# A change to a kernel

A Trainium2 kernel in raw Bass for eight cores. Each change is traced through the code before it is run; then its result is given, and at the end why.

## The inputs

From the reference program:

~~~python
kernel_name = 'mk_sandwich_d1_jaxref_1024_4cd6b0'
def setup_inputs(seed: int = 0):
    np.random.seed(seed)
    _w = jnp.asarray
    def _L0_attn_setup():
        import jax, jax.numpy as jnp
        import numpy as np
        B, N, QD = (4, 4096, 1024)
        HEADS, DIM_HEAD = (8, 64)
        HID = HEADS * DIM_HEAD
        SCALE = DIM_HEAD ** (-0.5)
        key = jax.random.key(seed)
        ks = jax.random.split(key, 6)
        s_in = 1.0 / np.sqrt(QD)
        s_h = 1.0 / np.sqrt(HID)
        return {'x': jax.random.normal(ks[0], (B, N, QD), dtype=jnp.float32), 'Wq': jax.random.uniform(ks[1], (QD, HID), jnp.float32, -s_in, s_in), 'Wk': jax.random.uniform(ks[2], (QD, HID), jnp.float32, -s_in, s_in), 'Wv': jax.random.uniform(ks[3], (QD, HID), jnp.float32, -s_in, s_in), 'Wo': jax.random.uniform(ks[4], (HID, QD), jnp.float32, -s_h, s_h), 'bo': jax.random.uniform(ks[5], (QD,), jnp.float32, -s_h, s_h)}
    _L0_attn_in = _L0_attn_setup()
    def _L0_ffn_setup():
        import jax, jax.numpy as jnp
        import numpy as np
        TOP_K = 2
        key = jax.random.key(seed)
        ks = jax.random.split(key, 8)
        B, S, D = (2, 2048, 1024)
        N_r, N_s = (16, 2)
        u = jax.random.normal(ks[0], (B, S, D), dtype=jnp.float32)
        centroids = jax.random.normal(ks[1], (N_r, D), dtype=jnp.float32)
        expert_biases = jnp.zeros((N_r,), dtype=jnp.float32)
        Wr = jax.random.normal(ks[2], (N_r, D, D), dtype=jnp.float32) * (1.0 / np.sqrt(D))
        br = jax.random.normal(ks[3], (N_r, D), dtype=jnp.float32) * 0.01
        Ws = jax.random.normal(ks[4], (N_s, D, D), dtype=jnp.float32) * (1.0 / np.sqrt(D))
        bs = jax.random.normal(ks[5], (N_s, D), dtype=jnp.float32) * 0.01
        return {'u': u, 'centroids': centroids, 'expert_biases': expert_biases, 'Wr': Wr, 'br': br, 'Ws': Ws, 'bs': bs}
    _L0_ffn_in = _L0_ffn_setup()
    _d = {
        "L0_attn_x": _L0_attn_in["x"],
        "L0_attn_Wq": _L0_attn_in["Wq"],
        "L0_attn_Wk": _L0_attn_in["Wk"],
        "L0_attn_Wv": _L0_attn_in["Wv"],
        "L0_attn_Wo": _L0_attn_in["Wo"],
        "L0_attn_bo": _L0_attn_in["bo"],
        "L0_ffn_centroids": _L0_ffn_in["centroids"],
        "L0_ffn_expert_biases": _L0_ffn_in["expert_biases"],
        "L0_ffn_Wr": _L0_ffn_in["Wr"],
        "L0_ffn_br": _L0_ffn_in["br"],
        "L0_ffn_Ws": _L0_ffn_in["Ws"],
        "L0_ffn_bs": _L0_ffn_in["bs"],
    }
    _x0 = _d["L0_attn_x"]
    _d["L0_attn_x"] = jax.random.normal(jax.random.fold_in(jax.random.key(seed), 1), (8, 4096, 1024), dtype=_x0.dtype)
    del _x0
    return _d
~~~

## The kernel

This version passes the check below. Parts that the changes do not touch are left out, as marked.

~~~python
from contextlib import contextmanager
import numpy as np
import ml_dtypes
import concourse.bass as bass
import concourse.mybir as mybir
from concourse.bass_utils import run_bass_kernel_spmd
F32 = mybir.dt.float32
BF16 = mybir.dt.bfloat16
U32 = mybir.dt.uint32
I32 = mybir.dt.int32
AF = mybir.ActivationFunctionType
ALU = mybir.AluOpType
AX = mybir.AxisListType
N_CORES = 8
NTOK = 4096
D = 1024
P = 128
NT = NTOK // P
# ... lines 19 to 23 left out
NE = 16
NSH = 2
EPS = 1e-5
CAP = NTOK // P
SURE = 2 * NTOK // P
NSLOT = 2 * NTOK // P + NE - 1
# ... lines 30 to 38 left out
class Queues:
    def __init__(self):
# ... lines 41 to 43 left out
        self.sem = {}
        self.seen = {}
# ... lines 46 to 48 left out
    def put(self, eng, key, fn, chan=None, n=1):
        chan, step = (chan, 16 * n) if chan else (eng, 1)
        self.count[chan] = self.count.get(chan, 0) + step
        assert key not in self.token, key
        self.token[key] = (chan, self.count[chan])
        self.lists[eng].append((fn, chan, step))
    def wait(self, e, *key):
        chan, value = self.token[key]
        mark = (self.now, chan)
        if self.seen.get(mark, 0) < value:
            self.seen[mark] = value
            e.wait_ge(self.sem[chan], value)
    def emit(self, eng, e):
        self.now = eng
        for fn, chan, step in self.lists[eng]:
# ... lines 64 to 66 left out
            if chan != eng:
                for one in done:
                    one.then_inc(self.sem[chan], 16)
            else:
                if done is not None:
                    done.then_inc(self.sem[chan], 1)
@contextmanager
def from_table(nc, e, prefix, tab, row, cols):
    first = nc.next_id()
    regs = [e.alloc_register(f"row{row}_{c}_{first}") for c, _ in cols]
    for reg, (c, _) in zip(regs, cols):
        e.reg_load(reg, tab[row:row + 1, c:c + 1])
    yield [(reg, e.snap(reg, donate=True).with_bounds(min_val=0, max_val=m)) for reg, (_, m) in zip(regs, cols)]
    for reg in regs:
        e.free_register(reg)
    for n in range(first, nc.next_id()):
        try:
            tmp = nc.lookup_reg(f"{prefix}_tmp_{n}")
        except ValueError:
            continue
        e.free_register(bass.RegisterHandle(name=tmp.name, engine=tmp.engine))
def build_nc():
    nc = bass.Bass("TRN2", target_bir_lowering=False)
# ... lines 90 to 110 left out
    yr = internal("yr", [NSLOT * P, D], F32)
    gtd = internal("gtd", [NE + NSH, NTOK], BF16)
    size = 212736
    base, _ = nc.bump_sbuf(size, "left", align_bytes=128)
    AT = nc.alloc_sbuf_tensor_at
    def at(name, shape, dt, off):
        return AT(name, shape, dt, offset=base + off)
    XH = 0
    WB = 131072
    V8 = WB + 3 * 16384
    CN = V8 + 8192
    xh = [at(f"xh{t}", [P, D], F32, XH + t * 4096) for t in range(NT)]
# ... lines 123 to 144 left out
    pos = const("pos", [P, 2 * NT], U32)
    gate = const("gate", [P, 2 * NT], F32)
    cA = const("cA", [P, NT], F32)
    nm2 = const("nm2", [P, NT], F32)
    rs2 = const("rs2", [P, NT], F32)
    nr2 = const("nr2", [P, NT], F32)
    eall = const("eall", [P, 2 * NT], F32)
    zidx = const("zidx", [P, NE + 1], U32)
    tabi = const("tabi", [P, 8], I32)
    bn = [const(f"bn{i}", [P, 12], F32) for i in range(2)]
    ag = [const(f"ag{i}", [P, 8], F32) for i in range(2)]
    lv = [const(f"lv{i}", [P, 4], F32) for i in range(2)]
    rs = [const(f"rs{i}", [P, 4], F32) for i in range(2)]
    nmk = [const(f"nmk{i}", [P, 4], F32) for i in range(2)]
    gmk = const("gmk", [P, 4], F32)
    dmk = const("dmk", [P, 4], F32)
    alk = const("alk", [P, 4], F32)
    sgk = [const(f"sgk{i}", [P, 4], F32) for i in range(2)]
    ssb = const("ssb", [P, 4], F32)
    nqm = [const(f"nqm{i}", [P, 8], F32) for i in range(2)]
    qsm = [const(f"qsm{i}", [P, 8], F32) for i in range(2)]
    rq = [const(f"rq{i}", [P, 8], F32) for i in range(2)]
    fb = [const(f"fb{i}", [P, 4], F32) for i in range(2)]
    sml = [const(f"sml{i}", [P, 16], F32) for i in range(2)]
    RO = cur[0]
    s4 = const("s4", [P, 64], F32)
    mx = const("mx", [P, 32], F32)
    mi = const("mi", [P, 32], U32)
    d4 = const("d4", [P, 68], F32)
    e4 = const("e4", [P, 68], F32)
    mf = const("mf", [P, 8], F32)
    oh = [const(f"oh{i}", [P, 64], F32) for i in range(2)]
    Mc = const("Mc", [P, 80], BF16)
    M4 = const("M4", [P, 64], BF16)
    rt1 = const("rt1", [P, 64], F32)
    rt2 = const("rt2", [P, 64], F32)
    Gb = const("Gb", [P, 64], BF16)
    assert cur[0] - RO >= 2 * D
    sm4 = const("sm4", [P, 4], F32)
    posf = const("posf", [P, 8], F32)
    TM = (cur[0] + 127) // 128 * 128
    assert TM + 17408 <= size, TM
    OV = RES * 4096
    xr = [at(f"xr{i}", [P, D], F32, OV + i * 4096) for i in range(4)]
    hT = [at(f"hT{i}", [P, 8 * 512], BF16, OV + 16384 + i * 8192) for i in range(2)]
    hb = [at(f"hb{i}", [P, D], BF16, OV + 32768 + i * 2048) for i in range(2)]
    ekT = [at(f"ekT{c}", [P, 512], BF16, OV + 36864 + c * 1024) for c in range(4)]
    ek = [at(f"ek{i}", [P, 1024], BF16, OV + 40960 + i * 2048) for i in range(2)]
    vb = [at(f"vb{i}", [P, 512], BF16, OV + 45056 + i * 1024) for i in range(4)]
    wqb = at("wqb", [P, 8 * HID], BF16, WB + 16384)
    wkb = at("wkb", [P, 8 * HID], BF16, WB + 24576)
    wob = at("wob", [P, 4 * D], BF16, WB + 24576)
    wvb = at("wvb", [P, 8 * HID], BF16, V8)
    Mb = at("Mb", [P, 4 * D], BF16, V8)
    qs = [at(f"qs{i}", [P, HID], F32, TM + i * 2048) for i in range(2)]
    qe = [at(f"qe{i}", [P, HID], F32, TM + 4096 + i * 2048) for i in range(2)]
    qn = [at(f"qn{i}", [P, HID], BF16, TM + 8192 + i * 1024) for i in range(2)]
    Esb = at("Esb", [P, 512], F32, TM + 10240)
    ctx = at("ctx", [P, 512], BF16, TM + 12288)
    ctxT = at("ctxT", [P, 512], BF16, TM + 13312)
    bo3 = at("bo3", [P, D], BF16, TM + 14336)
    bof = at("bof", [P, D], F32, WB + 32768)
    wsa = at("wsa", [P, D], F32, OV + 49152)
    wsb = at("wsb", [P, D], F32, OV + 53248)
    wsc = at("wsc", [P, D], BF16, OV + 57344)
    stg = [at(f"stg{i}", [P, QTR], BF16, OV + 59392 + i * 4096) for i in range(4)]
    qT = [at(f"qT{t}", [P, HID], BF16, WB + (t * 1024 if t < 16 else 32768 + (t - 16) * 1024))
          for t in range(NT)]
    ub = [at(f"ub{i}", [P, D], BF16, (WB + 16384 if i < 8 else TM + 4096 - 16384) + i * 2048) for i in range(NU)]
    uT = [at(f"uT{i}", [P, D], BF16, TM + i * 2048) for i in range(2)]
    gts = at("gts", [NE, 512], BF16, TM + 16384)
    ypos = at("ypos", [P, 2 * NT], U32, TM + 16384)
    yf = at("yf", [P, 2 * NT], F32, TM + 16640)
    zero = at("zero", [P, D], BF16, TM + 14336)
    wfull = at("wfull", [P, 3 * WSZ], BF16, WB)
    xs = [at(f"xs{i}", [P, D], BF16, V8 + i * 2048) for i in range(4)]
    xsT = [at(f"xsT{i}", [P, D], BF16, TM + i * 2048) for i in range(2)]
    ro = [at(f"ro{i}", [P, D], F32, TM + 4096 + i * 4096) for i in range(3)]
    rr = [at(f"rr{i}", [P, D], F32, WB + i * 4096) for i in range(5)]
    zo = [at(f"zo{i}", [P, D], F32, WB + 20480 + i * 4096) for i in range(2)]
# ... lines 225 to 231 stand in the diff
    pa = [PA(f"pa{i}", [P, 1024], F32) for i in range(2)]
    pm = [pa[0][:, 0:512], pa[0][:, 512:1024], pa[1][:, 0:512], pa[1][:, 512:1024]]
    pT = [PA(f"pT{i}", [P, 1024], BF16) for i in range(2)]
    pkf = PA("pkf", [P, 1024], F32)
    pK = [pkf[:, i * 512:(i + 1) * 512].bitcast(BF16) for i in range(2)]
    n16p = pkf[:, NB % 2 * 512 + 128:NB % 2 * 512 + 144]
    last_row = []
    Q = Queues()
    put, wait = Q.put, Q.wait
    class Ring:
        def __init__(self, n):
            self.n, self.users, self.rel = n, {}, []
        def take(self, key, release):
            k = len(self.rel)
            prev = self.rel[k - self.n] if k >= self.n else None
            self.rel.append(release)
            self.users[key] = (k % self.n, prev)
        def bank(self, key):
            return self.users[key][0]
        def free(self, e, key):
            prev = self.users[key][1]
            if prev is not None:
                wait(e, *prev)
    rT = Ring(2)
    rM = Ring(4)
    def setup():
        put("S", ("sq",), lambda e: [e.dma_start(out=sq[:], in_=sq_in[:])], "d_sq")
        for t in range(8):
            X(t)
        def v0(e):
            e.memset(epsc[:], EPS)
            e.memset(ones16[:], 1.0)
            e.memset(Mc[:], 0.0)
            return e.memset(ctx[:], 0.0)
        put("V", ("set",), v0)
        put("G", ("wk",), lambda e: (wait(e, "X", 0), [e.dma_start(out=wkb[:], in_=wk[:])])[-1], "d_wk")
        put("G", ("wv",), lambda e: (wait(e, "X", 3), [e.dma_start(out=wvb[:], in_=wv[:])])[-1], "d_wv")
        put("G", ("wq",), lambda e: (wait(e, "wk"), [e.dma_start(out=wqb[:], in_=wq[:])])[-1], "d_wq")
    def tables_in(g):
        if g == 1:
            put("S", ("bof",), lambda e: [e.dma_start(out=bof[:], in_=bo[:])], "d_bof")
            put("S", ("cst",), lambda e: [e.dma_start(out=cst[:], in_=cst_in[:])], "d_cst")
            put("S", ("ebr",), lambda e: [e.dma_start(out=ebr[:], in_=ebi[:])], "d_ebr")
            put("G", ("ct",), lambda e: [e.dma_start(out=ct[:], in_=cen[:])], "d_ct")
        if g == 2:
            B3()
            half_rows()
    def xt(t):
        return xh[t] if t < RES else xr[t % 4]
    def X(t):
        def f(e):
            if t >= RES + 4:
                wait(e, "H", t - 4)
            if t >= 8:
                wait(e, "X", t - 8)
            if t == 4:
                wait(e, "wk")
            return [e.dma_start(out=xt(t)[:], in_=xin[t * P:(t + 1) * P, :])]
        put("S", ("X", t), f, f"d_x{t % 8}")
    def ST(t):
        g, i = divmod(t, 4)
        def f(e):
            wait(e, "X", t)
            if g >= 2:
                wait(e, "RS", g - 2)
            b = bn[t % 2]
            e.bn_stats(b[:, 0:6], xt(t)[:, 0:512])
            e.bn_stats(b[:, 6:12], xt(t)[:, 512:1024])
            e.drain()
            return e.bn_aggr(ag[g % 2][:, 2 * i:2 * i + 2], b[:, 0:12])
        put("V", ("ST", t), f)
    def RS(g):
        def f(e):
            wait(e, "ST", 4 * g + 3)
            if g >= 2:
                wait(e, "H", 4 * g - 5)
            if g == 0:
                wait(e, "set")
            a = ag[g % 2][:].rearrange("p (i c) -> p i c", c=2)
            e.activation(lv[g % 2][:].rearrange("p (i c) -> p i c", c=1), a[:, :, 1:2], AF.Ln, bias=epsc[:])
# ... lines 312 to 314 left out
    def H(t):
        g, i = divmod(t, 4)
        def f(e):
            wait(e, "RS", g)
            if t >= 2:
                wait(e, "TH", t - 2)
# ... lines 321 to 323 left out
    def TH(t):
        key = ("TH", t)
        rT.take(key, ("EH", t))
        def f(e):
            wait(e, "H", t)
            if t == 0:
                wait(e, "sq")
            rT.free(e, key)
            b = pT[rT.bank(key)]
            for k in range(8):
                m = e.transpose(b[:, k * P:(k + 1) * P], hb[t % 2][:, k * P:(k + 1) * P], eye)
            return m
        put("P", key, f)
    def EH(t):
        g, i = divmod(t, 4)
        def f(e):
            wait(e, "TH", t)
            if g >= 2:
                wait(e, "Q", 4 * (g - 2) + 3)
            o = hT[g % 2][:].rearrange("p (k n) -> p k n", k=8)[:, :, i * P:(i + 1) * P]
            return e.copy(o, pT[rT.bank(("TH", t))][:].rearrange("p (k n) -> p k n", k=8))
        put("A", ("EH", t), f)
    def K(g, c):
        key = ("K", g, c)
        rM.take(key, ("KE", g, c))
        def f(e):
            wait(e, "EH", 4 * g + 3)
# ... lines 351 to 371 left out
    def KE(g, c):
        def f(e):
# ... lines 374 to 376 left out
            if g >= 2:
                wait(e, "EU", g - 2)
# ... lines 379 to 398 left out
    def V(t):
# ... lines 400 to 402 left out
        def f(e):
            wait(e, "EH", t)
# ... lines 405 to 419 left out
    def E(g):
        key = ("E", g)
        rM.take(key, ("EU", g))
# ... lines 423 to 433 left out
    def AL(g):
        put("V", ("DK", g), lambda e: (wait(e, "EU", g - 1), wait(e, "AL", g - 1) if g > 1 else 0, e.drain(),
                                       e.tensor_tensor(dmk[:], nmk[g % 2][:], nmk[(g - 1) % 2][:], ALU.subtract))[-1])
        def f(e):
            wait(e, "DK", g)
            wait(e, "EU", g - 1)
            return e.activation(alk[:], dmk[:], AF.Exp)
        put("A", ("AL", g), f)
    def EU(g):
        def f(e):
            wait(e, "E", g)
            b = pm[rM.bank(("E", g))]
            wait(e, "KE", g, 3)
            if g == 0:
                e.tensor_copy(ssb[:], sgk[0][:])
                return e.tensor_copy(Esb[:], b)
            wait(e, "AL", g)
            if g == NG - 1:
                for c in range(4):
                    for h in range(2):
                        r = slice(h * DH, (h + 1) * DH)
                        k = slice(c * P + h * DH, c * P + (h + 1) * DH)
                        e.scalar_tensor_tensor(ctx[r, k], Esb[r, k], alk[r, c:c + 1], b[r, k], ALU.mult, ALU.add)
                return e.tensor_tensor(ssb[:], ssb[:], alk[:], ALU.mult)
            e.tensor_tensor(ssb[:], ssb[:], alk[:], ALU.mult)
            for c in range(4):
                e.scalar_tensor_tensor(Esb[:, c * P:(c + 1) * P], Esb[:, c * P:(c + 1) * P], alk[:, c:c + 1],
                                       b[:, c * P:(c + 1) * P], ALU.mult, ALU.add)
            e.drain()
            return e.tensor_tensor(ssb[:], ssb[:], sgk[g % 2][:], ALU.add)
        put("V", ("EU", g), f)
    def QQ(t):
        g, i = divmod(t, 4)
        key = ("Q", t)
# ... lines 468 to 481 left out
    def QS(t):
        def f(e):
            wait(e, "Q", t)
            if t >= 2:
                wait(e, "QE", t - 2)
            b = pm[rM.bank(("Q", t))]
# ... lines 488 to 529 left out
    def WSL(k):
# ... lines 531 to 534 left out
        put("S", ("WSA", k), la, "d_wsa", 2)
# ... lines 536 to 542 left out
    def WSO(k):
# ... lines 544 to 546 left out
        put("S", ("WSO", k), st, "d_wso")
# ... lines 548 to 551 left out
        n, c = quarter(q)
        def f(e):
            if q >= 4:
                wait(e, "PS", q - 4)
            return [e.dma_start(out=stg[q % 4][:], in_=wr[n][:, c])]
        put("G", ("PL", q), f, f"d_pl{q % 4}")
    def PS(q):
        n, c = quarter(q)
        def f(e):
            wait(e, "PL", q)
            return [e.dma_start(out=wbf[n][:, c], in_=stg[q % 4][:])]
        put("S", ("PS", q), f, f"d_ps{q % 4}")
    def X4(g, i):
        if 4 * g + 8 + i < NT:
            X(4 * g + 8 + i)
    def first_pass():
        for t in range(4):
            ST(t)
        RS(0)
        for t in range(4):
            H(t)
            TH(t)
            EH(t)
        for g in range(NG):
            n = [4 * g + 4 + i for i in range(4)] if g + 1 < NG else []
            p = [4 * g - 4 + i for i in range(4)] if g else []
            t = [4 * g + i for i in range(4)]
            if g:
                WSO(g - 1)
            WSL(g)
            K(g, 0)
            if p:
                TQ(p[1])
                QR(p[3])
                QN(p[3])
            if n:
                ST(n[0])
            KM(g, 0)
            if p:
                EQ(p[1])
            KE(g, 0)
            tables_in(g)
            PL(3 * g)
            K(g, 1)
            if p:
                TQ(p[2])
            if n:
                ST(n[1])
            KM(g, 1)
            if p:
                EQ(p[2])
            KE(g, 1)
            K(g, 2)
            if p:
                TQ(p[3])
            if n:
                ST(n[2])
            KM(g, 2)
            if p:
                EQ(p[3])
            KE(g, 2)
            K(g, 3)
            TK(g, 0)
            if n:
                ST(n[3])
                RS(g + 1)
            KM(g, 3)
            KE(g, 3)
            WSD(g)
            PL(3 * g + 1)
            V(t[0])
            TK(g, 1)
            if g:
                AL(g)
            if n:
                H(n[0])
            X4(g, 0)
            EV(t[0])
            PS(3 * g)
            V(t[1])
# ... lines 632 to 648 stand in the diff
            EV(t[2])
            EK(g, 0)
            EK(g, 1)
# ... lines 652 to 673 stand in the diff
            QS(t[1])
            QR(t[0])
# ... lines 676 to 686 stand in the diff
                TC()
            QE(t[2])
            PS(3 * g + 2)
            QQ(t[3])
            if n:
                TQ(t[0])
            QS(t[3])
            QR(t[2])
            QN(t[2])
            if n:
                EQ(t[0])
            QE(t[3])
        WSO(NG - 1)
        t = NT - 1
        TQ(t - 2)
        EQ(t - 2)
        QR(t)
        QN(t)
        middle()
        TQ(t - 1)
        EQ(t - 1)
        W(0)
        TQ(t)
        EQ(t)
    def WO():
        def wo_f(e):
            wait(e, "K", NG - 1, 3)
            return [e.dma_start(out=wob[:], in_=wo[:])]
        put("G", ("wo",), wo_f, "d_wo")
    def TC():
        key = ("TC",)
        rT.take(key, ("EC",))
        def tc(e):
            wait(e, "EU", NG - 1)
            rT.free(e, key)
            for c in range(4):
                m = e.transpose(pT[rT.bank(key)][:, c * P:(c + 1) * P], ctx[:, c * P:(c + 1) * P], eye)
            return m
        put("P", key, tc)
        put("V", ("EC",), lambda e: (wait(e, "TC"), e.tensor_copy(ctxT[:], pT[rT.bank(key)][:, 0:512]))[-1])
        def div(e):
            e.tensor_tensor(ssb[:], ssb[:], sgk[(NG - 1) % 2][:], ALU.add)
            e.drain()
            e.reciprocal(ssb[:], ssb[:])
            e.drain()
            return e.tensor_scalar(ssb[:], ssb[:], SCALE, None, ALU.mult)
        put("V", ("DIV",), div)
    def middle():
        for c in range(4):
            for o in range(2):
                mk = ("MM", c, o)
                rM.take(mk, ("ME", c, o))
                def mm(e, c=c, o=o, mk=mk):
                    wait(e, "EC")
                    wait(e, "wo")
                    rM.free(e, mk)
                    return e.matmul(pm[rM.bank(mk)], ctxT[:, c * P:(c + 1) * P],
                                    wob[:, c * D + o * 512:c * D + (o + 1) * 512], start=True, stop=True)
                put("P", mk, mm)
                def me(e, c=c, o=o, mk=mk):
                    wait(e, *mk)
                    wait(e, "V", NT - 1)
                    dst = Mb[:, c * D + o * 512:c * D + (o + 1) * 512]
                    wait(e, "DIV")
                    if o:
                        return e.tensor_scalar(dst, pm[rM.bank(mk)], ssb[:, c:c + 1], None, ALU.mult)
                    return e.activation(dst, pm[rM.bank(mk)], AF.Copy, scale=ssb[:, c:c + 1])
                put("V" if o else "A", ("ME", c, o), me)
    def B3():
        def b3(e):
            wait(e, "bof")
            e.tensor_copy(bo3[:], bof[:])
            e.drain()
            e.tensor_tensor(bof[:], bof[:], bo3[:], ALU.subtract)
            e.drain()
            e.tensor_copy(bo3[32:64, :], bof[32:64, :])
            e.tensor_copy(bo3[64:96, :], bof[64:96, :])
            e.drain()
            e.tensor_tensor(bof[64:96, :], bof[64:96, :], bo3[64:96, :], ALU.subtract)
            e.drain()
            return e.tensor_copy(bo3[64:96, :], bof[64:96, :])
        put("V", ("B3",), b3)
    def X2(t):
        def f(e):
            wait(e, "Q", NT - 1)
# ... lines 772 to 776 left out
            return [e.dma_start(out=xh[t][:], in_=xin[t * P:(t + 1) * P, :])]
        put("S", ("X2", t), f, f"d_xx{t}")
# ... lines 779 to 815 left out
    def Y(t):
        def f(e):
# ... lines 818 to 821 left out
            e.scalar_tensor_tensor(xh[t][:], pa[t % 2][:], rs[t % 2][:, 0:1], xh[t][:], ALU.mult, ALU.add,
# ... lines 823 to 828 left out
    def SQ(t):
        def f(e):
# ... lines 831 to 834 left out
            e.activation(un(t)[:], xh[t][:], AF.Square, bias=nm2[:, t:t + 1], accum_out=sml[t % 2][:, 1:2])
# ... lines 836 to 844 left out
    def U(t):
        def f(e):
            wait(e, "SQ", t)
            if t % 2:
                return e.tensor_scalar(un(t)[:], xh[t][:], nm2[:, t:t + 1], rs2[:, t:t + 1], ALU.add, ALU.mult)
            e.drain()
            return e.activation(un(t)[:], xh[t][:], AF.Identity, bias=nr2[:, t:t + 1], scale=rs2[:, t:t + 1])
# ... lines 852 to 869 left out
    batch_of = [b for b, (_, w) in enumerate(BATCHES) for _ in range(w)]
# ... lines 871 to 929 left out
        before = BATCHES[b - 1][1] if b else 4
# ... lines 931 to 994 left out
    def EG(b):
# ... lines 996 to 1005 left out
        put("S", ("GD", b), g, "d_gd")
# ... lines 1007 to 1023 left out
    def SCAT(b, part=None):
        t0, w = BATCHES[b]
        def f(e):
# ... lines 1027 to 1034 left out
            return [e.indirect_dma_start(
                out=xd[:], out_offset=bass.IndirectOffsetOnAxis(ap=pos[:, col(t, k):col(t, k) + 1], axis=0),
# ... lines 1037 to 1106 left out
    def tables():
# ... lines 1108 to 1171 left out
        def tb(e):
# ... lines 1173 to 1241 left out
            return e.tensor_copy(tabi[:, 0:7], tf[:, 0:7])
        put("V", ("TB",), tb)
    def ZF(n):
        def f(e):
# ... lines 1246 to 1251 left out
            return [e.indirect_dma_start(
                out=xd[:], out_offset=bass.IndirectOffsetOnAxis(ap=zidx[:, n:n + 1], axis=0),
# ... lines 1254 to 1286 left out
    def fetch(e, b, src, part):
        for h in part:
            e.dma_start(out=wfull[:, b * WSZ + h * QTR:b * WSZ + (h + 1) * QTR],
                        in_=src[:, h * QTR:(h + 1) * QTR]).then_inc(Q.sem[f"d_w{b}"], 16)
    def by_buffer(e, buf, one):
        with e.If_eq(buf, 0):
            one(0)
        with e.Else():
            with e.If_eq(buf, 1):
                one(1)
            with e.Else():
                one(2)
    def WL(j, h):
        def f(e):
            wait(e, "TB")
            wait(e, "MM2", j - 1)
            with from_table(nc, e, "Pool", tabi, j, ((2, NE - 1), (3, 2))) as ((reg, val), (buf, _)):
                with e.If_ne(reg, 0):
                    src = wr[bass.ds(val, 1), :, :].rearrange("a p c -> (a p) c")
                    by_buffer(e, buf, lambda b: fetch(e, b, src, (2 * h, 2 * h + 1)))
        Q.own("G", f)
    def WH(j):
        def f(e):
# ... lines 1310 to 1315 left out
            with from_table(nc, e, "Pool", tabi, j, ((4, NE), (3, 2))) as ((reg, val), (buf, _)):
                with e.If_ne(reg, 0):
                    src = wbf[bass.ds(val, 1), :, :].rearrange("a p c -> (a p) c")
                    by_buffer(e, buf, lambda b: fetch(e, b, src, range(4)))
        Q.own("G", f)
    xb = xd.rearrange("(b p) d -> b p d", p=P)
    def unless_last(e, buf, sem, dma):
        with e.If_ne(buf, 3):
            dma().then_inc(sem, 16)
        with e.Else():
            e.nop().then_inc(sem, 16)
    def XL(j):
        def f(e):
# ... lines 1329 to 1340 left out
            cols = ((5, NE * CAP - 1), (0, 3)) if j >= SURE else ((5, NE * CAP - 1),)
            with from_table(nc, e, "SP", tabi, j, cols) as regs:
                def dma():
                    rows = xb[bass.ds(regs[0][1], 1), :, :].rearrange("a p d -> (a p) d")
                    return e.dma_start(out=xs[j % 4][:], in_=rows)
                if j < SURE:
                    dma().then_inc(Q.sem[f"d_xl{j % 4}"], 16)
                else:
                    unless_last(e, regs[1][0], Q.sem[f"d_xl{j % 4}"], dma)
                return []
        put("S", ("XL", j), f, f"d_xl{j % 4}")
    def TX2(j):
        key = ("TX2", j)
        rT.take(key, ("EX", j))
        def f(e):
            wait(e, "XL", j)
            rT.free(e, key)
            for k in range(8):
                m = e.transpose(pT[rT.bank(key)][:, k * P:(k + 1) * P], xs[j % 4][:, k * P:(k + 1) * P], eye)
            return m
        put("P", key, f)
    def EX(j):
        def f(e):
            wait(e, "TX2", j)
            if j == 0:
                wait(e, "SC", NT - 1)
            if j == 1:
                wait(e, "TB")
            if j >= 2:
                wait(e, "MM2", j - 2)
            if j >= SURE:
                wait(e, "EX", j - 2)
            b = pT[rT.bank(("TX2", j))]
            if j % 2:
                return e.tensor_copy(xsT[1][:], b[:])
            return e.copy(xsT[0][:], b[:])
        put("V" if j % 2 else "A", ("EX", j), f)
    def MM2(j):
        def f(e, o):
            wait(e, "EX", j)
            if j == 0:
                wait(e, "Y", NT - 1)
            if j >= 2:
                wait(e, "EO", j - 2, o)
        def arrival(e, b, first):
            loads = ([(NE, 2)], [(v + 1, v // 2) for v in range(2, 15, 2)],
                     [(v + 1, v // 2 + 1) for v in range(1, 14, 2)])[b]
            with e.If_ne(first, 0):
                for code, m in loads:
                    if code == NE or code <= j + 1:
                        with e.If_eq(first, code):
                            e.wait_ge(Q.sem[f"d_w{b}"], 64 * m)
        def both(e, b, first):
            if j:
                arrival(e, b, first)
            for o in range(2):
                for k in range(8):
                    c = b * WSZ + k * D + o * 512
                    m = e.matmul(pa[j % 2][:, o * 512:(o + 1) * 512], xsT[j % 2][:, k * P:(k + 1) * P],
                                 wfull[:, c:c + 512], start=(k == 0), stop=(k == 7))
                m.then_inc(Q.sem["P"], 1)
        def f0(e):
            f(e, 0)
            f(e, 1)
            if j == 0:
                wait(e, "LD0", 0)
                both(e, 0, None)
                return
            if j == 1:
                wait(e, "TB")
            with from_table(nc, e, "PE", tabi, j, ((0, 3), (1, NE))) as ((buf, _), (first, _)):
                with e.If_eq(buf, 0):
                    both(e, 0, first)
                with e.Else():
                    with e.If_eq(buf, 1):
                        both(e, 1, first)
                    with e.Else():
                        both(e, 2, first)
        Q.count["P"] = Q.count.get("P", 0) + 1
        Q.token[("MM1", j)] = ("P", Q.count["P"])
        put("P", ("MM2", j), f0)
    def EO(j, o):
        def f(e):
            wait(e, "MM1" if o == 0 else "MM2", j)
            if j < 3:
                wait(e, "SCAT", NB - 2)
                wait(e, "SCAT", NB - 1)
                if j == 2:
                    for n in range(8, NE + 1):
# ... lines 1430 to 1452 stand in the diff
            if not passed:
                seen = dict(Q.seen)
            else:
                seen = passed[0][2]
            reg = e.alloc_register(f"pass{j}")
            e.reg_load(reg, tabi[j:j + 1, 0:1])
            for o in range(2):
                wait(e, "EO", j - 2, o)
            branch = e.If_ne(reg, 3)
            branch.__enter__()
            passed.append((j, branch, seen, reg))
        Q.own("P", f)
    def PASSED():
        def f(e):
            total = Q.token[("MM2", NSLOT - 1)][1]
            while passed:
                j, branch, seen, reg = passed.pop()
                branch.__exit__(None, None, None)
                with e.Else():
                    e.matmul(pa[j % 2][:, 0:P], eye, eye, start=True, stop=True).then_inc(
                        Q.sem["P"], total - skipped_from[j])
                e.free_register(reg)
            Q.seen.clear()
            Q.seen.update(seen)
        Q.own("P", f)
    skipped_from = {}
    def experts():
        ZF(0)
        LD0(2)
        ZF(NE)
        for n in range(1, 8):
            ZF(n)
        for j in range(4):
            XL(j)
        TX2(0)
        EX(0)
        for j in range(NSLOT):
            if j >= SURE:
                skipped_from[j] = Q.count["P"]
                PASS(j)
            if j + 4 < NSLOT:
                XL(j + 4)
            if j == 0:
                MM2(0)
            if j + 1 < NSLOT:
                TX2(j + 1)
                EX(j + 1)
            if j:
                MM2(j)
            EO(j, 0)
            EO(j, 1)
            YS(j)
            if j == 1:
                RW(NB - 1)
                TG(NB - 1)
                EG(NB - 1)
            if 5 <= j < 9:
                YP(j - 5)
            if j == 9:
                BR()
            if j + 1 < NSLOT:
                WL(j + 1, 0)
                WH(j + 1)
            if j == 0:
                for n in range(8, NE):
                    ZF(n)
            if j >= 1:
                WL(j, 1)
        PASSED()
    def BR():
        def brx_f(e):
            wait(e, "YP", 3)
            return [e.dma_start(out=brx[0:NE, :], in_=brr[:])]
        put("G", ("BRX",), brx_f, "d_brx")
        put("G", ("BSX",), lambda e: [e.dma_start(out=brx[NE:NE + NSH, :], in_=bss[:])], "d_bsx")
    def slots_done(e):
        wait(e, "MM2", NSLOT - 1)
    def GT(c):
        def f(e):
            if c == 0:
                wait(e, "GD", NB - 1)
                wait(e, "HD")
                slots_done(e)
            if c >= 2:
                wait(e, "SH", 8 * (c - 1) - 1)
            return [e.dma_start(out=gtx[c % 2][:], in_=gtd[:, c * (NTOK // 4):(c + 1) * (NTOK // 4)])]
# ... lines 1539 to 1551 stand in the diff
                return e.activation(ub2[t % 4][:], xh[t][:], AF.Identity, bias=nr2[:, t:t + 1], scale=rs2[:, t:t + 1])
            return e.tensor_scalar(ub2[t % 4][:], xh[t][:], nm2[:, t:t + 1], rs2[:, t:t + 1], ALU.add, ALU.mult)
        put("V" if t % 2 else "A", ("UR", t), f)
    def TS(t):
        key = ("TS", t)
        rT.take(key, ("ES", t))
        def f(e):
            wait(e, "UR", t)
            rT.free(e, key)
            for k in range(8):
                m = e.transpose(pT[rT.bank(key)][:, k * P:(k + 1) * P], ub2[t % 4][:, k * P:(k + 1) * P], eye)
            return m
        put("P", key, f)
    def ES(t):
        def f(e):
            wait(e, "TS", t)
            if t == 0:
                slots_done(e)
            if t >= 2:
                wait(e, "SH", t - 2)
            return e.activation(uT2[t % 2][:], pT[rT.bank(("TS", t))][:], AF.Copy, scale=0.5)
        put("A", ("ES", t), f)
    def SH(t):
        def f(e):
            wait(e, "ES", t)
            if t == 0:
                e.wait_ge(Q.sem["d_w2"], 64 * 8)
                wait(e, "BRX")
                wait(e, "BSX")
                wait(e, "EO", NSLOT - 1, 0)
                wait(e, "EO", NSLOT - 1, 1)
            if t >= 2:
                wait(e, "C1", t - 2)
            if t % 8 == 0:
                wait(e, "GTX", t // 8)
            for o in range(2):
                b = pa[t % 2][:, o * 512:(o + 1) * 512]
                e.matmul(b, gtx[t // 8 % 2][:, t % 8 * P:(t % 8 + 1) * P], brx[:, o * 512:(o + 1) * 512],
                         start=True, stop=False)
                e.matmul(b, eye, ub2[t % 4][:, o * 512:(o + 1) * 512], start=False, stop=False)
                for k in range(8):
                    m = e.matmul(b, uT2[t % 2][:, k * P:(k + 1) * P],
                                 wfull[:, 2 * WSZ + k * D + o * 512:2 * WSZ + k * D + (o + 1) * 512],
                                 start=False, stop=(k == 7))
            return m
        put("P", ("SH", t), f)
    def RG(t, k):
        n = 2 * t + k
        def f(e):
            if n == 0:
                slots_done(e)
                for j in range(NSLOT - 3, NSLOT):
                    wait(e, "YS", j)
            if n >= 5:
                wait(e, "C2" if (n - 5) % 2 else "C1", (n - 5) // 2)
            c = col(t, k)
            return [e.indirect_dma_start(
                out=rr[n % 5][:], out_offset=None, in_=yr[:],
                in_offset=bass.IndirectOffsetOnAxis(ap=ypos[:, c:c + 1], axis=0),
                bounds_check=last_row[1], oob_is_err=False)]
        put("G", ("RG", t, k), f, f"d_rg{n % 5}")
    def CC(t):
        a = acc[t % 3]
        def f(e):
            wait(e, "SH", t)
            wait(e, "RG", t, 0)
            if t >= 3:
                wait(e, "O", t - 3)
            return e.scalar_tensor_tensor(a[:], rr[2 * t % 5][:], gate[:, col(t, 0):col(t, 0) + 1], pa[t % 2][:],
                                          ALU.mult, ALU.add)
        put("V", ("C1", t), f)
        def g(e):
            wait(e, "RG", t, 1)
            wait(e, "C1", t)
            if t >= 2:
                wait(e, "RF", t - 2)
            e.scalar_tensor_tensor(a[:], rr[(2 * t + 1) % 5][:], gate[:, col(t, 1):col(t, 1) + 1],
                                   a[:], ALU.mult, ALU.add, accum_out=sml[t % 2][:, 0:1])
            e.drain()
            return e.tensor_scalar(sml[t % 2][:, 1:2], sml[t % 2][:, 0:1], -1.0 / D, None, ALU.mult)
# ... lines 1632 to 1652 left out
    def Z(t):
        def f(e):
# ... lines 1655 to 1657 left out
            return e.activation(zo[t % 2][:], xh[t][:], AF.Identity, bias=fb[t % 2][:, 0:1])
        put("A", ("Z", t), f)
    def O(t):
# ... lines 1661 to 1668 left out
        put("S", ("OUT", t), h, f"d_o{t % 2}")
    def last_pass():
# ... lines 1671 to 1710 left out
        put("S", ("END",), end)
    def half_rows():
        hv = at("hv", [NSH, 512], BF16, TM + 16384)
# ... lines 1714 to 1720 left out
        put("S", ("HD",), g, "d_hd", 8)
# ... lines 1722 to 1727 left out
    for b in range(3):
        Q.count.setdefault(f"d_w{b}", 0)
    for name in Q.count:
        Q.sem[name] = nc.alloc_semaphore("s_" + name)
    with nc.Block() as block:
        @block.sync
        def _(e):
            Q.emit("S", e)
        @block.gpsimd
        def _(e):
            for name, n in (("list", NE * NTOK), ("slot", NSLOT * P)):
                last_row.append(e.alloc_register("last_" + name))
                e.reg_mov(last_row[-1], n - 1)
            Q.emit("G", e)
        @block.tensor
        def _(e):
            Q.emit("P", e)
        @block.vector
        def _(e):
            Q.emit("V", e)
        @block.scalar
        def _(e):
            Q.emit("A", e)
# ... lines 1751 to 1764 left out
def kernel(L0_attn_x, L0_attn_Wq, L0_attn_Wk, L0_attn_Wv, L0_attn_Wo,
# ... lines 1766 to 1793 left out
    in_maps = [dict(com, xin=np.ascontiguousarray(x[b])) for b in range(N_CORES)]
    res = run_bass_kernel_spmd(nc, in_maps, core_ids=list(range(N_CORES)))
    return np.stack([r["out"] for r in res.results], axis=0)
~~~

## The check

Each version is built for the chip and then run in the instruction-level simulator with its race detector on. The run must end, and the outputs must be finite and agree with the reference within bounds. A version can fail by a data race, a semaphore race, a deadlock, NaN or inf, wrong values, a read of memory that it has not written, or a refusal by the build. The simulator fills memory that was never written with NaN and refuses most reads of bytes that still belong to an earlier tile. The race detector takes semaphore waits and drains, with what follows from them, as order. Queue order serves between TensorE's matmuls and transposes, except in the row-tile case below; on another engine it does not order a compute instruction's write after an earlier compute instruction's read, whatever the distance. It also counts as data races, when nothing orders them, two engines on one PSUM bank and 32-partition quadrant, reads included; two matmuls from different row tiles of one tiling mode into one bank and quadrant; and two Pool instructions in which different Q7 cores both read or both write the same 16 partitions, the cores being counted from each operand's start partition. A wait on an engine's compute instruction covers its earlier compute instructions. Most reads of SBUF or PSUM bytes last written under another tensor's name are refused, padding included.

## Change 1, to the kernel above

~~~diff
--- before.py
+++ after.py
@@ -225,7 +225,7 @@
     uT2 = [at(f"uT2_{i}", [P, D], BF16, WB + 28672 + i * 2048) for i in range(2)]
     gtx = [at(f"gtx{i}", [NE + NSH, NTOK // 4], BF16, V8 + i * 2048) for i in range(2)]
     acc = [at(f"acc{i}", [P, D], F32, TM + i * 4096) for i in range(3)]
-    ub2 = [at(f"ub2_{i}", [P, D], BF16, (TM + 12288 if i < 2 else V8) + i * 2048) for i in range(4)]
+    ub2 = [at(f"ub2_{i}", [P, D], BF16, (V8 + 4096 if i < 2 else TM + 8192) + i * 2048) for i in range(4)]
     brx = at("brx", [NE + NSH, D], BF16, RO)
     assert TM + 17408 <= size, (TM, size)
     PA = nc.alloc_psum_tensor
@@ -632,17 +632,14 @@
             TK(g, 2)
             if n:
                 H(n[1])
-                TH(n[0])
             X4(g, 1)
-            if n:
-                EH(n[0])
             EV(t[1])
             V(t[2])
             TK(g, 3)
             if n:
-                TH(n[1])
+                TH(n[0])
                 H(n[2])
-                EH(n[1])
+                EH(n[0])
             X4(g, 2)
             if g == NG - 1:
                 WO()
@@ -652,22 +649,24 @@
             PL(3 * g + 2)
             V(t[3])
             if n:
-                TH(n[2])
+                TH(n[1])
                 H(n[3])
-                EH(n[2])
+                EH(n[1])
             X4(g, 3)
             EV(t[3])
             PS(3 * g + 1)
             QQ(t[0])
             if n:
-                TH(n[3])
-                EH(n[3])
+                TH(n[2])
+                EH(n[2])
             else:
                 E(g)
             QS(t[0])
             QE(t[0])
             QQ(t[1])
             if n:
+                TH(n[3])
+                EH(n[3])
                 E(g)
             else:
                 EU(g)
@@ -676,11 +675,11 @@
             QN(t[0])
             QE(t[1])
             QQ(t[2])
-            if n:
-                EU(g)
             QS(t[2])
             QR(t[1])
             QN(t[1])
+            if n:
+                EU(g)
             if not n:
                 TQ(t[0])
                 EQ(t[0])
@@ -1430,23 +1429,40 @@
                         wait(e, "ZF", n)
             else:
                 wait(e, "YS", j - 3)
+            if j >= SURE:
+                wait(e, "EO", j - 3, o)
             s = slice(o * 512, (o + 1) * 512)
             if o == 0:
                 return e.copy(ro[j % 3][:, s], pa[j % 2][:, s])
             return e.tensor_copy(ro[j % 3][:, s], pa[j % 2][:, s])
         put("A" if o == 0 else "V", ("EO", j, o), f)
     yb = yr.rearrange("(b p) d -> b p d", p=P)
+    def ys(j):
+        return f"d_ys{j % 3}" if j < SURE else f"d_ye{j}"
     def YS(j):
         def f(e):
             if j == 0:
                 wait(e, "EO", 0, 0)
                 wait(e, "EO", 0, 1)
                 return [e.dma_start(out=yr[0:P, :], in_=ro[0][:])]
-            with from_table(nc, e, "SP", tabi, j, ((6, NSLOT - 1),)) as ((_, place),):
-                wait(e, "EO", j, 0)
-                wait(e, "EO", j, 1)
-                return [e.dma_start(out=yb[bass.ds(place, 1), :, :].rearrange("a p d -> (a p) d"), in_=ro[j % 3][:])]
-        put("S", ("YS", j), f, f"d_ys{j % 3}")
+            cols = ((6, NSLOT - 1), (0, 3)) if j >= SURE else ((6, NSLOT - 1),)
+            with from_table(nc, e, "SP", tabi, j, cols) as regs:
+                def rows():
+                    wait(e, "EO", j, 0)
+                    wait(e, "EO", j, 1)
+                    return e.dma_start(out=yb[bass.ds(regs[0][1], 1), :, :].rearrange("a p d -> (a p) d"),
+                                       in_=ro[j % 3][:])
+                if j < SURE:
+                    return [rows()]
+                seen = dict(Q.seen)
+                with e.If_ne(regs[1][0], 3):
+                    rows().then_inc(Q.sem[ys(j)], 16)
+                with e.Else():
+                    e.dma_start(out=yr[j * P:(j + 1) * P, :], in_=xh[j - SURE][:]).then_inc(Q.sem[ys(j)], 16)
+                Q.seen.clear()
+                Q.seen.update(seen)
+            return []
+        put("S", ("YS", j), f, ys(j))
     passed = []
     def PASS(j):
         def f(e):
@@ -1539,13 +1555,12 @@
         put("S", ("GTX", c), f, f"d_gtx{c % 2}")
     def UR(t):
         def f(e):
-            if t < 2:
-                wait(e, "YS", NSLOT - 1)
-                wait(e, "YS", NSLOT - 2)
-                wait(e, "YS", NSLOT - 3)
             if t >= 4:
                 wait(e, "SH", t - 4)
             elif t >= 2:
+                for j in range(NSLOT - 3, NSLOT):
+                    wait(e, "YS", j)
+            else:
                 slots_done(e)
             if t % 2 == 0:
                 wait(e, "NR")
~~~

### Trace

1. Hunks in order.
- `ub2`: slots 0 and 1 move to V8+4096..V8+8192; slots 2 and 3 move to TM+12288..TM+16384.
- `first_pass`: TH/EH of the next group move about one stage later; EU(g) moves after QS/QR/QN. This touches pT banks (rT), pm banks (rM), hb and hT.
- EO: for j >= SURE, a wait on EO(j-3, o) is added.
- YS: for j >= SURE, each slot gets its own semaphore `d_ye{j}`, and a branch on `tabi[j, 0]`. The Else side copies `xh[j - SURE]` into `yr` and omits the EO waits.
- UR: t = 0, 1 wait on `slots_done`; t = 2, 3 wait on YS(76), YS(77), YS(78).

2. Constants: NT = 32, SURE = 2*4096/128 = 64, NSLOT = 64+15 = 79. Slots 64..78 therefore take the new path, fifteen new semaphores. The kernel's printed channels fit in the 256 on the core, of which some are reserved, with these added; the exact total depends on lines left out.

3. `ub2` slots 0 and 1. The bytes V8+4096..8192 are xs[2] and xs[3], last filled by XL and read by TX2. gtx ends at V8+4096, so it does not overlap. UR(0) and UR(1) wait `MM2(NSLOT-1)`. That token comes after every executed TX2 on TensorE, and each TX2 waited for its XL. On the skipped path, XL issues a `nop`, so no DMA is outstanding. This closes.

4. `ub2` slots 2 and 3. The bytes TM+12288..16384 are ro[2]: slot 2 is its first 2048 bytes, slot 3 its second. acc ends at TM+12288. The last user of ro[2] is j = 77 (77 % 3 = 2): EO(77,0) on ScalarE, EO(77,1) on VectorE, then YS(77). Does the wait on YS(77) still imply the two copies? Only inside `with e.If_ne(regs[1][0], 3)`. On the Else side YS(77) reads xh[13] and never waits EO(77). UR(2) then writes bytes EO(77,0) wrote with no printed wait on that copy; the same engine issues both. The wait `NR` is defined in lines left out. This remains a write-after-write suspicion, and step 8 returns to it.

5. `first_pass`. H(n2) waits TH(n0), which is put just before it; H(n3) waits TH(n1), likewise. TH(n2) and TH(n3) follow H(n2) and H(n3). EH(n3) still precedes K(g+1,0), which waits `"EH", 4*g+3` of its own group. In rM the takes after Q(t1) are E, Q(t2), Q(t3), K(g+1,0), K(g+1,1); K(g+1,1) is the fourth after E and needs EU(g). EU(g) is put before QE(t3), with all its producers earlier, so no cycle shows. hT is guarded by the wait on Q(4*(g-2)+3), and hb by H's wait. AL(g+1) waits EU(g), still earlier on VectorE. The bodies of TK, EK and QR are left out, so their banks cannot be checked; nothing printed breaks.

6. YS bookkeeping. For j >= 64, `f` returns an empty list, and each branch attaches one `then_inc(..., 16)`; `put` counts 16 for `d_ye{j}`. Either branch meets the token exactly once. `Q.seen` is saved and restored around the branch, so waits inside the taken side are not relied on later. EO(75) waits YS(72), which the Else side also meets. No hang. The Else source xh[0..14] holds finished rows: MM2(0) waited Y(31), and SyncE earlier waited EO tokens that follow it. Operand shapes agree, [128,1024] fp32 both sides.

7. The semaphore split. Formerly the channel was `d_ys{j % 3}`, cumulative, so waiting for YS(76), YS(77), YS(78) meant every earlier YS had landed. Now each of these is a private count of 16. Who waits for YS(64)..YS(75)? EO(j) waits YS(j-3), for j = 67..78, on ScalarE and VectorE. RG(0,0) on the Pool queue waits `slots_done` and `for j in range(NSLOT - 3, NSLOT): wait(e, "YS", j)`, only 76..78. Does the chain reach back?
- If all 79 slots are used: YS(78) waits EO(78,*), which waited YS(75), and earlier EOs cover 64..74. Closed.
- If slots run out at s: 8192 assignments over 16 experts with rounding up to 128 give about 64+8 = 72 blocks, and 79 needs nearly every remainder to be tiny. Take s = 72. PASS(72) waits EO(70), skips, and the Else matmul raises TensorE's count to the total. YS(71) on SyncE waits EO(71,*), which waited YS(68). YS(72)..YS(78) take the Else side with no EO wait. So the waits on 76..78 plus `slots_done` prove YS up to 68 only.

YS(69), YS(70), YS(71), real result rows in `yr`, have been issued but nobody on the Pool queue has waited for their completion. YS(72)..YS(75), writing yr[72*128..], are likewise unwaited. EO(72)..EO(78) wait for them, yet no printed wait carries that to RG(0,0). The first five gathers carry no other printed wait: `if n >= 5` brings C1, which through SH(0)'s wait on EO(78) would close it, too late for n = 0..4.

8. Does DMA order help? The Trainium skill's DMA page says that DMAs are not ordered by queue or engine, and only a completion semaphore shows that data landed. YS runs on SP's queue, RG on Pool's. Tokens 0..383 gather 640 rows spread over the experts' blocks, so rows of blocks written by YS(69..71) are very likely among them. This is a DRAM write and read with nothing between them. As to step 4: SH(0) waits EO(78), but UR(2) need not follow SH(0), so that wait does not close the write-after-write at UR(2).

9. Other overlaps. No printed line of the last pass writes xh[8..14], so the Else reads by YS(72..78) meet no later write; closed. EO's new same-engine wait on EO(j-3, o) restores order on ro where YS no longer carries it. rr and yr bounds are unchanged.

10. Weighing. The riskiest fault is the gather from `yr`: it occurs whenever some slots are unused, almost sure with these counts, and RG's three waits no longer cover the separate semaphores. The ro[2] write-after-write at UR(2) and UR(3) comes near the same time. Both are unordered accesses, no hang or wrong shape. The body of `last_pass` is left out and could hold a closing wait. The forecast is a data race.

Verdict before the run: it fails with a data race (chance of passing: 23 in 100).

### Result

The version passed the check. It also gave the right result on a Trainium2 chip.

## Why change 1 passed

A near version failed with a semaphore race:

~~~text
SemaphoreRace: SP (I-2112) increments semaphore 170:s_d_ys0 from 400 to 416 and is not ordered after DVE (I-33965)'s wait for it >= 400, which can be met by SP (I-2032) (incremented it to 400) and also by this update: on hardware the wait may pass after either.
~~~

From that version to this one:

~~~diff
--- before.py
+++ after.py
@@ -1438,4 +1438,6 @@
         put("A" if o == 0 else "V", ("EO", j, o), f)
     yb = yr.rearrange("(b p) d -> b p d", p=P)
+    def ys(j):
+        return f"d_ys{j % 3}" if j < SURE else f"d_ye{j}"
     def YS(j):
         def f(e):
@@ -1455,11 +1457,11 @@
                 seen = dict(Q.seen)
                 with e.If_ne(regs[1][0], 3):
-                    rows().then_inc(Q.sem[f"d_ys{j % 3}"], 16)
+                    rows().then_inc(Q.sem[ys(j)], 16)
                 with e.Else():
-                    e.dma_start(out=yr[j * P:(j + 1) * P, :], in_=xh[j - SURE][:]).then_inc(Q.sem[f"d_ys{j % 3}"], 16)
+                    e.dma_start(out=yr[j * P:(j + 1) * P, :], in_=xh[j - SURE][:]).then_inc(Q.sem[ys(j)], 16)
                 Q.seen.clear()
                 Q.seen.update(seen)
             return []
-        put("S", ("YS", j), f, f"d_ys{j % 3}")
+        put("S", ("YS", j), f, ys(j))
     passed = []
     def PASS(j):
~~~

The riskiest place is the new Else arm of `YS`: from slot 64 it issues its DMA without waiting for `EO(j)`. Before the change every `YS(j)` with j >= 1 waited for both halves of `EO(j)`, so `EO(j)`'s own wait on `YS(j-3)` was over before `YS(j)` could raise the shared count.

The near version kept `d_ys{j % 3}`. On `d_ys0`, `YS(72)` is the 25th increment, 25*16 = 400, and `YS(75)` makes 416. Among the printed lines, the only VectorE wait for 400 is `EO(75,1)`'s `wait(e, "YS", j - 3)`. The increment is then the Else arm of `YS(75)`, because the first arm waits for `EO(75,1)` and would be ordered after it. The rule behind the message: an increment is a race when it is ordered neither after a wait that it can also meet nor after the increments which that wait counted.

`return f"d_ys{j % 3}" if j < SURE else f"d_ye{j}"` gives each slot from 64 a semaphore of its own with one increment of 16, whichever arm runs. The last shared ones, `YS(61)` to `YS(63)`, still wait for their `EO`.

The gathers from `yr` hold by the skill's DMA page: a semaphore increment lands after every earlier write from that SDMA engine. All `YS` leave SP in order with 128 rows, hence 16 engines, so `YS(78)`'s full 16 implies the earlier ones. Whether the detector credits this is not shown.

The trace in hindsight. Step 8 went wrong at "This is a DRAM write and read with nothing between them"; that only a completion semaphore shows that data landed is true. It assumed that a DMA's semaphore speaks for that DMA alone, and so did step 7's "prove YS up to 68 only" and step 10's "RG's three waits no longer cover the separate semaphores". The DMA page says that data writes are unordered, but that the increment is strongly ordered behind earlier writes of the same engine. With 128 rows in every `YS`, `wait(e, "YS", j)` for 76 to 78 covers slots 69 to 75 on the chip.

Step 7 called the separate semaphores the danger; it did not ask what sharing would do once the Else arm skips `EO`. Counting 400 and 416 shows it.

Steps 4 and 8 left `ub2` slots 2 and 3 open. `EO(77,0)` and `UR(2)` both run on ScalarE and touch the first half of `ro[2]`; `EO(77,1)` and `UR(3)` both run on VectorE and touch the second. The skill calls both queues strict FIFO, and `UR` also waits for `YS(77)`, the reader when its first arm runs. Since the version passed, step 10's "Both are unordered accesses" is too strong for this pair as well, though what the detector takes as the order of the two writes is not shown.

To carry over. When a branch lets a DMA skip the wait that used to precede its increment, check every wait on that semaphore which the increment could also meet. Before calling an earlier DMA unwaited, check whether a later one, issued in order on the same queue and the same SDMA engines, covers it by its strongly ordered increment.
